# A change to a kernel

A Trainium2 kernel in Tile for eight cores. Each change is traced through the code before it is run; then its result is given, and at the end why.

## The inputs

The reference program's inputs, by name, type and shape, before any split over the cores:

~~~text
x: bfloat16 [1, 384, 384, 128]
L0_conv_norm_g: bfloat16 [128]
L0_conv_norm_b: bfloat16 [128]
L0_conv_Wl: bfloat16 [128, 128]
L0_conv_bl: bfloat16 [128]
L0_conv_Wlg: bfloat16 [128, 128]
L0_conv_blg: bfloat16 [128]
L0_conv_Wr: bfloat16 [128, 128]
L0_conv_br: bfloat16 [128]
L0_conv_Wrg: bfloat16 [128, 128]
L0_conv_brg: bfloat16 [128]
L0_conv_onorm_g: bfloat16 [128]
L0_conv_onorm_b: bfloat16 [128]
L0_conv_Wout: bfloat16 [128, 128]
L0_conv_bout: bfloat16 [128]
L0_conv_Wg: bfloat16 [128, 128]
L0_conv_bg: bfloat16 [128]
L1_conv_W_left: bfloat16 [128, 128]
L1_conv_b_left: bfloat16 [128]
L1_conv_W_right: bfloat16 [128, 128]
L1_conv_b_right: bfloat16 [128]
L1_conv_W_gate: bfloat16 [128, 128]
L1_conv_b_gate: bfloat16 [128]
L1_conv_W_eq: bfloat16 [128, 128]
L1_conv_b_eq: bfloat16 [128]
L1_conv_W_out: bfloat16 [128, 128]
L1_conv_b_out: bfloat16 [128]
L1_conv_ln_scale: bfloat16 [128]
L1_conv_ln_bias: bfloat16 [128]
~~~

## The kernel

This version passes the check below.

~~~python
import contextlib
from concourse import mybir
from concourse.kernels.custom_comms.operand import get_peer_info
from concourse.libnrt import PhysicalAddress, logical_to_physical_core_id
from concourse.masks import make_identity
BF = mybir.dt.bfloat16
F32 = mybir.dt.float32
I32 = mybir.dt.int32
ALU = mybir.AluOpType
ACT = mybir.ActivationFunctionType
GROUPS = [list(range(8))]
N = 384
C = 128
ROWS = 48
NB = 4
RB = 12
EPS = 1e-5
MAGIC = 0x5F3759DF
def input_shard_spec():
    return {"x": (None, ("core_a", "core_b", "hbm"), None, None)}
def _pa(arm, rank):
    logical = arm.logical - arm.logical % 8 + rank
    return PhysicalAddress.from_phys(logical_to_physical_core_id(logical, arm.node_id_4), node_id=arm.node_id_4)
def _moments(E, pool, st, nm, rstd, n, tag):
    def tmp(k, dt=F32):
        return pool.tile([128, n], dt, tag=tag + k, name=tag + k)
    d, m, v, i, y, t = tmp("d"), tmp("m"), tmp("v"), tmp("i", I32), tmp("y"), tmp("t")
    E.tensor_tensor(d, st[:, :, 1], st[:, :, 4], ALU.subtract)
    E.scalar_tensor_tensor(m, st[:, :, 2], EPS * C, st[:, :, 5], ALU.add, ALU.add)
    E.scalar_tensor_tensor(d, d, 0.25, d, ALU.mult, ALU.mult)
    E.scalar_tensor_tensor(v, m, 1.0 / C, d, ALU.mult, ALU.add)
    E.tensor_scalar(i, v.bitcast(I32), 1, None, ALU.logical_shift_right)
    E.tensor_scalar(y.bitcast(I32), i, -1, MAGIC, ALU.mult, ALU.add)
    if nm is not None:
        E.tensor_tensor(nm, st[:, :, 1], st[:, :, 4], ALU.add)
        E.tensor_scalar(nm, nm, -0.5, None, ALU.mult)
    for k in range(2):
        E.tensor_tensor(t, y, y, ALU.mult)
        E.scalar_tensor_tensor(t, t, -0.5, v, ALU.mult, ALU.mult)
        E.scalar_tensor_tensor(rstd if k else y, t, 1.5, y, ALU.add, ALU.mult)
def kernel(tc, ins, outs):
    nc = tc.nc
    x, out = ins["x"], outs[0]
    V, S, G, T = nc.vector, nc.scalar, nc.gpsimd, nc.tensor
    with contextlib.ExitStack() as es, contextlib.ExitStack() as es_p1:
        const = es.enter_context(tc.sbuf_pool(name="const", bufs=1))
        big = es.enter_context(tc.sbuf_pool(name="big", bufs=1))
        lrp = es.enter_context(tc.sbuf_pool(name="lrp", bufs=1))
        LB = 8 * 48 * RB * 2
        L = [lrp.tile([128, 8, 3, 16, RB], BF, name=f"L{b}", offset=b * LB) for b in range(NB)]
        Rr = big.tile([128, 48, 3, 8, NB, 4], BF, name="Rr")
        sx = const.tile([128, ROWS], F32, name="sx")
        p1 = es_p1.enter_context(tc.sbuf_pool(name="p1", bufs=2, reuse_waits="tile"))
        X = [p1.tile([128, 4, 3, 128], BF, name=f"X{k}", bufs=1) for k in range(ROWS // 4)]
        def xrow(r):
            return X[r // 4][:, r % 4]
        def load_x(k):
            nc.sync.dma_start(out=X[k].rearrange("p r s c -> p r (s c)"),
                              in_=x[0, 4 * k:4 * k + 4].rearrange("r (p s) c -> p r (s c)", s=3))
        load_x(0)
        ident = const.tile([128, 128], BF, name="ident")
        make_identity(nc, ident)
        ones = const.tile([128, 1], BF, name="ones")
        V.memset(ones, 1.0)
        Wcat = const.tile([128, 512], BF, name="Wcat")
        Wout = const.tile([128, 128], BF, name="Wout")
        Wg = const.tile([128, 128], BF, name="Wg")
        Wle = const.tile([128, 128], BF, name="Wle")
        Wgate = const.tile([128, 128], BF, name="Wgate")
        WrF = const.tile([128, 128], F32, name="WrF")
        WoC = const.tile([128, 128], BF, name="WoC")
        CC = const.tile([128, 128], BF, name="CC")
        lnsb = const.tile([128, 2, 128], BF, name="lnsb")
        vec = const.tile([128, 16], F32, name="vec")
        bo, bgx, ble, bgt, b384, bout1 = (vec[:, k:k + 1] for k in range(6))
        warm = const.tile([128, 1], BF, name="warm")
        S.activation(warm, ones, ACT.Sigmoid)
        groups = [(0, 2), (2, 6), (6, 12), (12, 24), (24, 36), (36, 48)]
        gst = {}
        def stats_rows(g, rows):
            r0, r1 = groups[g]
            if g not in gst:
                gst[g] = (p1.tile([128, 36, 6], F32, name="st"), p1.tile([128, 36], F32, name="nm"),
                          p1.tile([128, 36], F32, name="rstd"))
            for r in rows:
                for s in range(3):
                    V.bn_stats(gst[g][0][:, (r - r0) * 3 + s], xrow(r)[:, s])
            if r1 - 1 in rows:
                nt = 3 * (r1 - r0)
                st, nm, rstd = gst[g]
                _moments(V, p1, st[:, 0:nt], nm[:, 0:nt], rstd[:, 0:nt], nt, f"a{nt}_")
        stats_rows(0, range(0, 2))
        with tc.sbuf_pool(name="prep", bufs=1) as pp, tc.psum_pool(name="prepp", bufs=1) as pps:
            vrow = pp.tile([2, 128], BF, name="vrow")
            raw = pp.tile([128, 4, 128], BF, name="raw")
            brow = pp.tile([1, 4, 128], BF, name="brow")
            for k, nme in enumerate(("norm_g", "norm_b")):
                nc.scalar.dma_start(out=vrow[k:k + 1, :], in_=ins["L0_conv_" + nme][None, :])
            for k, nme in enumerate(("Wl", "Wr", "Wlg", "Wrg")):
                (nc.sync if k % 2 else nc.scalar).dma_start(out=raw[:, k], in_=ins["L0_conv_" + nme][:, :])
            for k, nme in enumerate(("bl", "br", "blg", "brg")):
                (nc.sync if k % 2 else nc.scalar).dma_start(out=brow[:, k], in_=ins["L0_conv_" + nme][None, :])
            vps = pps.tile([128, 2], BF, name="vps")
            T.transpose(vps, vrow, ident[0:2, 0:2])
            vc = pp.tile([128, 2], F32, name="vc")
            V.tensor_copy(vc, vps)
            A0 = pp.tile([128, 128], BF, name="A0")
            G.affine_select(out=A0, in_=ident, pattern=[[0, 128]], compare_op=ALU.is_gt,
                            fill=-1.0, base=127, channel_multiplier=-1)
            M = pp.tile([128, 128], BF, name="M")
            V.tensor_scalar(M, A0, vc[:, 0:1], None, ALU.mult)
            V.tensor_copy(M[:, 127:128], vc[:, 1:2])
            e127 = pp.tile([1, 128], BF, name="e127")
            V.memset(e127, 0.0)
            V.memset(e127[:, 127:128], 1.0)
            wps = pps.tile([128, 512], F32, name="wps")
            T.matmul(wps, M, raw.rearrange("c g h -> c (g h)"), start=True, stop=False)
            T.matmul(wps, e127, brow.rearrange("c g h -> c (g h)"), start=False, stop=True)
            V.tensor_copy(Wcat, wps)
        for k in range(1, ROWS // 4):
            load_x(k)
        with tc.psum_pool(name="ps1", bufs=2, reuse_waits="tile") as ps1:
            zbuf = [p1.tile([128, 6, 128], BF, name=f"z{k}", bufs=1) for k in range(4)]
            for zb in zbuf:
                G.memset(zb, 1.0)
            last = {}
            def normalise(t):
                r = 2 * t
                g = next(k for k, (a, e) in enumerate(groups) if a <= r < e)
                st, nm, rstd = gst[g]
                z = zbuf[t % 4]
                for k in range(6):
                    rr = r + k // 3
                    i = (rr - groups[g][0]) * 3 + k % 3
                    eng = V if t == 0 and k % 2 else G
                    inst = eng.tensor_scalar(z[:, k, 0:127], xrow(rr)[:, k % 3, 0:127],
                                             nm[:, i:i + 1], rstd[:, i:i + 1], ALU.add, ALU.mult)
                last[G] = inst
                if g + 1 < len(groups):
                    a, e = groups[g + 1]
                    n = (groups[g][1] - groups[g][0]) // 2
                    i = (r - groups[g][0]) // 2
                    per = -(-(e - a) // max(1, n - 1 if n > 3 else n))
                    rows = range(min(e, a + i * per), min(e, a + i * per + per))
                    if len(rows):
                        return lambda: stats_rows(g + 1, rows)
                return lambda: None
            def project(t, LRs):
                r = 2 * t
                z = zbuf[t % 4]
                zfull = ps1.tile([128, 8, 128], BF, name="zps")
                zps = zfull[:, 0:6]
                sxp = zfull[:, 6:8].rearrange("p a b -> p (a b)").bitcast(F32)
                for k in range(6):
                    T.transpose(zps[:, k], z[:, k], ident)
                for k in range(6):
                    T.matmul(sxp[:, k // 3:k // 3 + 1], xrow(r + k // 3)[:, k % 3], ones,
                             start=(k % 3 == 0), stop=(k % 3 == 2))
                zT = p1.tile([128, 6, 128], BF, name="zT")
                S.copy(zT, zps)
                V.tensor_copy(sx[:, r:r + 2], sxp[:, 0:2])
                for q in range(2):
                    rr = r + q
                    pos = (rr % RB % 3) * 4 + rr % RB // 3
                    pr = ps1.tile([128, 3, 512], F32, name="pr")
                    for k in range(3):
                        T.matmul(pr[:, k], zT[:, 3 * q + k], Wcat, start=True, stop=True)
                    sg = p1.tile([128, 3, 256], BF, name="sg")
                    last[S] = S.activation(sg, pr[:, :, 256:512], ACT.Sigmoid)
                    last[V] = V.tensor_tensor(
                        LRs[:, :, :, :, :, pos].rearrange("p l d s h -> p s (l d) h"),
                        pr[:, :, 0:256].rearrange("p s (m h) -> p s m h", h=16),
                        sg.rearrange("p s (m h) -> p s m h", h=16), ALU.mult)
            def exchange(b, LRs):
                Rt = p1.tile([128, 8, 3, 16, RB], BF, name="Rt")
                with tc.collective(replica_groups=GROUPS, shared_outs=[Rt, L[b]], sems=2) as cc:
                    inc = [cc.remote_dma_broadcast_einops(
                        dst.rearrange("p e s h r -> p e (s h r)"),
                        LRs[:, k].rearrange("p e s h r -> p e (s h r)"),
                        remote_sem=cc.sems[k], rearrange="R p S f -> S p R f")
                        for k, dst in ((1, Rt), (0, L[b]))]
                    cc.wait_inc(cc.sems[1], inc[0], acquire=[Rt])
                    cc.wait_inc(cc.sems[0], inc[1], acquire=[L[b]])
                return Rt
            def reorder(b, Rt, late):
                for sp, E in enumerate((G, V, S)):
                    with tc.issue_after(last[E].ins) if late else contextlib.nullcontext():
                        (E.copy if E is S else E.tensor_copy)(
                            Rr[:, :, sp, :, b, :],
                            Rt[:, :, :, :, sp * 4:sp * 4 + 4].rearrange("p e s h u -> p (s h) e u"))
            normalise(0)()
            Rts = {}
            for t in range(ROWS // 2):
                b = t // 6
                if t % 6 == 0:
                    LRs = p1.tile([128, 2, 8, 3, 16, RB], BF, name="LRs")
                more = normalise(t + 1) if t + 1 < ROWS // 2 else None
                project(t, LRs)
                if more:
                    more()
                if t % 6 == 5:
                    Rts[b] = exchange(b, LRs)
                if t % 6 == 4 and b:
                    reorder(b - 1, Rts[b - 1], True)
                if t == 7:
                    _late_weights(tc, nc, ps1, ins, ident, Wout, Wg, Wle, Wgate, WrF, WoC, CC, lnsb,
                                  bo, bgx, ble, bgt, b384, bout1)
            reorder(NB - 1, Rts[NB - 1], False)
        es_p1.close()
        with tc.sbuf_pool(name="p2", bufs=2, reuse_waits="tile") as p2, \
                tc.psum_pool(name="ps2", bufs=1, reuse_waits="tile") as ps2:
            crs, css, stats, xrs, subs = {}, {}, {}, {}, {}
            P = [{} for _ in range(ROWS // 2)]
            def bank2():
                return ps2.tile([128, 2, 512], F32, name="mm", bufs=3)
            def einsum_group(b, i):
                if i == 0:
                    css[b] = p2.tile([128, 8, RB, 3, 16], BF, name="cs", bufs=1)
                sp, half = i // 2, i % 2
                ep = bank2()
                for hl in range(8):
                    h = half * 8 + hl
                    for s in range(3):
                        T.matmul(ep[:, hl // 4, hl % 4 * 96:hl % 4 * 96 + 96],
                                 Rr[:, s * 16 + h, sp].rearrange("p e b u -> p (e b u)"),
                                 L[b][:, :, s, h, :], start=(s == 0), stop=(s == 2))
                for c in range(2):
                    dst = css[b][:, :, :, sp, half * 8 + c * 4:half * 8 + c * 4 + 4].rearrange("p d r l -> p (d r) l")
                    src = ep[:, c, 0:384].rearrange("p (l f) -> p f l", l=4)
                    (V.tensor_copy if (b == 0 and c) else S.copy)(dst, src)
            def core_exchange(b):
                cs = css[b]
                cr = p2.tile([128, 8, RB, 3, 16], BF, name="cr", bufs=3)
                with tc.collective(replica_groups=GROUPS, shared_outs=[cr], sems=1) as cc:
                    inc = cc.remote_dma_broadcast_einops(
                        cr.rearrange("p d r s h -> p d (r s h)"),
                        cs.rearrange("p d r s h -> p d (r s h)"),
                        remote_sem=cc.sems[0], rearrange="R p S f -> S p R f")
                    cc.wait_inc(cc.sems[0], inc, acquire=[cr])
                crs[b] = cr
                stats[b] = (p2.tile([128, RB * 3, 6], F32, name="st2"),
                            p2.tile([128, RB * 3], F32, name="nm2"),
                            p2.tile([128, RB * 3], F32, name="rstd2"))
            def core_stats(b, sub):
                st, nm, rstd = stats[b]
                for t in range(sub * 12, sub * 12 + 12):
                    V.bn_stats(st[:, t], crs[b][:, :, t // 3, t % 3, :])
                w = slice(sub * 12, sub * 12 + 12)
                _moments(V, p2, st[:, w], nm[:, w], rstd[:, w], 12, "b")
            def where(t):
                k = t // 2
                return k // 3, k % 3, t % 2
            def load(k):
                b, sub = k // 3, k % 3
                xrs[k] = p2.tile([128, 4, 3, 128], BF, name="xr", bufs=3)
                i0 = RB * b + sub
                nc.sync.dma_start(out=xrs[k].rearrange("p r s c -> p r (s c)"),
                                  in_=x[0, i0:i0 + 10:3].rearrange("r (p s) c -> p r (s c)", s=3))
            def mm(W, rhs):
                ps = bank2()
                for q in range(2):
                    T.matmul(ps[:, q, 0:N], W, rhs[:, q], start=True, stop=True)
                return ps
            def stage_a(t):
                b, sub, rp = where(t)
                d = P[t]
                xps = ps2.tile([128, 2, 3, 128], BF, name="tp", bufs=2)
                for q in range(2):
                    for s in range(3):
                        T.transpose(xps[:, q, s], xrs[t // 2][:, rp * 2 + q, s], ident)
                d["xT"] = xT = p2.tile([128, 2, N], BF, name="xT", bufs=6)
                S.activation(xT, xps.rearrange("h q s p -> h q (s p)"), ACT.Identity, bias=bout1)
                gp = mm(Wg, xT)
                d["g"] = p2.tile([128, 2, N], BF, name="g_", bufs=6)
                S.activation(d["g"], gp[:, :, 0:N], ACT.Sigmoid, bias=bgx)
            def stage_n(t):
                b, sub, rp = where(t)
                st, nm, rstd = stats[b]
                P[t]["n"] = n_ = p2.tile([128, 2, 3, 128], BF, name="n_", bufs=3)
                for q in range(2):
                    pos = sub * 4 + rp * 2 + q
                    for s in range(3):
                        i = pos * 3 + s
                        G.tensor_scalar(n_[:, q, s].rearrange("p (e h) -> p e h", e=8), crs[b][:, :, pos, s, :],
                                        nm[:, i:i + 1], rstd[:, i:i + 1], ALU.add, ALU.mult)
            def stage_b(t):
                n_ = P[t]["n"]
                nps = ps2.tile([128, 2, 3, 128], BF, name="tp", bufs=2)
                for q in range(2):
                    for s in range(3):
                        T.transpose(nps[:, q, s], n_[:, q, s], ident)
                P[t]["nT"] = p2.tile([128, 2, N], BF, name="nT")
                S.copy(P[t]["nT"], nps.rearrange("h q s p -> h q (s p)"))
            def stage_c(t):
                d = P[t]
                zo = mm(Wout, d["nT"])
                d["sz"] = p2.tile([128, 2], F32, name="sz", bufs=3)
                d["zg"] = p2.tile([128, 2, N], BF, name="zg", bufs=3)
                for q in range(2):
                    V.scalar_tensor_tensor(d["zg"][:, q], zo[:, q, 0:N], bo, d["g"][:, q], ALU.add, ALU.mult,
                                           accum_out=d["sz"][:, q:q + 1])
                d["x1"] = p2.tile([128, 2, N], BF, name="x1", bufs=3)
                V.tensor_tensor(d["x1"], d["zg"], d["xT"], ALU.add)
                b, sub, rp = where(t)
                i0 = b * RB + sub + rp * 6
                V.tensor_tensor(d["sz"], d["sz"], sx[:, i0:i0 + 4:3], ALU.add)
            def stage_d(t):
                d = P[t]
                gt = mm(Wgate, d["x1"])
                gs = p2.tile([128, 2, N], BF, name="gs")
                S.activation(gs, gt[:, :, 0:N], ACT.Sigmoid, bias=bgt)
                le = mm(Wle, d["x1"])
                rsp = le[:, 1, N:N + 2]
                T.matmul(rsp, WrF, d["sz"], start=True, stop=True)
                d["y"] = y = d["zg"]
                V.scalar_tensor_tensor(y, le[:, :, 0:N], ble, gs, ALU.add, ALU.mult)
                rs = p2.tile([128, 2], F32, name="rs")
                V.tensor_scalar(rs, rsp, b384, None, ALU.add)
                d["Wi"] = p2.tile([128, 2, 128], BF, name="Wi")
                for q in range(2):
                    V.tensor_scalar(d["Wi"][:, q], WoC, rs[:, q:q + 1], None, ALU.mult)
            def stage_e(t):
                d = P[t]
                k, rp = t // 2, t % 2
                if rp == 0:
                    subs[k] = (p2.tile([128, 2, 6, 128], BF, name="u"), p2.tile([128, 12, 6], F32, name="st3"))
                u, st = subs[k]
                fin = bank2()
                for q in range(2):
                    for s in range(3):
                        f = fin[:, q, s * 128:s * 128 + 128]
                        T.matmul(f, d["y"][:, q, s * 128:s * 128 + 128], d["Wi"][:, q], start=True, stop=False)
                        T.matmul(f, d["x1"][:, q, s * 128:s * 128 + 128], CC, start=False, stop=True)
                S.copy(u[:, rp].rearrange("p (q s) c -> p q (s c)", q=2), fin[:, :, 0:N])
                for i in range(6):
                    V.bn_stats(st[:, rp * 6 + i], u[:, rp, i])
            def stage_f(k):
                u, st = subs[k]
                rs3 = p2.tile([128, 12], F32, name="rs3")
                _moments(V, p2, st, None, rs3, 12, "f")
                subs[k] = (u, rs3, p2.tile([128, 12, 128], BF, name="o", bufs=3))
            def stage_g(k, rp):
                u, rs3, o = subs[k]
                u, rs3, o = u[:, rp], rs3[:, rp * 6:rp * 6 + 6], o[:, rp * 6:rp * 6 + 6]
                for t in range(6):
                    S.activation(u[:, t], u[:, t], ACT.Copy, scale=rs3[:, t:t + 1])
                V.tensor_tensor(u, u, lnsb[:, 0:1].to_broadcast([128, 6, 128]), ALU.mult)
                G.tensor_tensor(o, u, lnsb[:, 1:2].to_broadcast([128, 6, 128]), ALU.add)
            def send(k):
                o = subs[k][2].rearrange("p (r s) c -> p r (s c)", s=3)
                b, sub = k // 3, k % 3
                if k % 2:
                    land = lrp.tile([128, 7, 4, N], BF, name=f"land{k}", offset=0)
                else:
                    land = p2.tile([128, 7, 4, N], BF, name="land", bufs=1)
                def rows(r):
                    i0 = ROWS * r + RB * b + sub
                    return out[0, i0:i0 + 10:3].rearrange("u (p s) c -> p u (s c)", s=3)
                with tc.collective(replica_groups=GROUPS, shared_outs=[land], sems=1, stream="land",
                                   alternate_barrier_sems=True) as cc:
                    for arm in tc.SwitchCoreId([mybir.EngineType.Pool, mybir.EngineType.SP], n=128):
                        me = arm.logical % 8
                        if me == 0:
                            cc.wait_entry_barrier(synchronizes=[land])
                            total = sum(bin(get_peer_info(_pa(arm, r), arm.pa).peer_dma_mask).count("1")
                                        for r in range(1, 8))
                            cc.wait_inc(cc.sems[0], total, acquire=[land])
                            nc.sync.dma_start(out=rows(0), in_=o)
                            for r in range(1, 8):
                                nc.sync.dma_start(out=rows(r), in_=land[:, r - 1])
                        else:
                            peer = get_peer_info(arm.pa, _pa(arm, 0))
                            cc.remote_dma(land[:, me - 1], o, remote_sem=cc.sems[0],
                                          pid=peer.peer_pid, routing_id=peer.peer_routing_id,
                                          dma_engine_mask=peer.peer_dma_mask)
            LEAD = 3
            NP = ROWS // 2
            load(0)
            load(1)
            load(2)
            for i in range(6):
                einsum_group(0, i)
            core_exchange(0)
            for t in range(LEAD + 1):
                stage_a(t)
            for i in range(6):
                einsum_group(1, i)
            core_exchange(1)
            core_stats(0, 0)
            core_stats(0, 1)
            stage_n(0)
            for t in range(NP + 5):
                if 3 <= t < NP + 3:
                    stage_e(t - 3)
                if 2 <= t < NP + 2:
                    stage_d(t - 2)
                if 1 <= t < NP + 1:
                    stage_c(t - 1)
                if t < NP:
                    stage_b(t)
                if t + 1 < NP:
                    stage_n(t + 1)
                if t + LEAD + 1 < NP:
                    if t % 2 == 0 and (t + LEAD + 1) // 2 + 1 < 12 and (t + LEAD + 1) // 2 + 1 not in xrs:
                        load((t + LEAD + 1) // 2 + 1)
                    stage_a(t + LEAD + 1)
                if t < 6:
                    einsum_group(2 + t // 3, t % 3 * 2)
                    einsum_group(2 + t // 3, t % 3 * 2 + 1)
                    if t == 2:
                        core_exchange(2)
                if t == 6:
                    core_exchange(3)
                if t % 2 == 0 and t // 2 + 2 < 12:
                    core_stats((t // 2 + 2) // 3, (t // 2 + 2) % 3)
                if t >= 5 and t % 2 == 1:
                    stage_f((t - 5) // 2)
                    stage_g((t - 5) // 2, 0)
                if t >= 6 and t % 2 == 0:
                    stage_g((t - 6) // 2, 1)
                if t >= 8 and t % 2 == 0:
                    send((t - 8) // 2)
            send(11)
def _late_weights(tc, nc, pps, ins, ident, Wout, Wg, Wle, Wgate, WrF, WoC, CC, lnsb,
                  bo, bgx, ble, bgt, b384, bout1):
    V, T = nc.vector, nc.tensor
    with tc.sbuf_pool(name="prep2", bufs=1) as pp:
        cols = ("L0_conv_onorm_g", "L0_conv_onorm_b", "L0_conv_bout", "L0_conv_bg", "L1_conv_b_left",
                "L1_conv_b_right", "L1_conv_b_gate", "L1_conv_b_eq", "L1_conv_b_out")
        vrow = pp.tile([9, 128], BF, name="vrow2")
        for k, nme in enumerate(cols):
            nc.sync.dma_start(out=vrow[k:k + 1, :], in_=ins[nme][None, :])
        w5 = pp.tile([128, 7, 128], BF, name="w5")
        for k, nme in enumerate(("L0_conv_Wout", "L0_conv_Wg", "L1_conv_W_left", "L1_conv_W_eq",
                                 "L1_conv_W_gate", "L1_conv_W_out", "L1_conv_W_right")):
            nc.sync.dma_start(out=w5[:, k], in_=ins[nme][:, :])
        lnrow = pp.tile([1, 2, 128], BF, name="lnrow")
        nc.sync.dma_start(out=lnrow[:, 0], in_=ins["L1_conv_ln_scale"][None, :])
        nc.sync.dma_start(out=lnrow[:, 1], in_=ins["L1_conv_ln_bias"][None, :])
        psb = pps.tile([128, 8, 128], BF, name="zps").rearrange("p a b -> p (a b)")
        ps = psb.bitcast(F32)
        T.transpose(psb[:, 0:9], vrow, ident[0:9, 0:9])
        vb = pp.tile([128, 9], BF, name="vb")
        V.tensor_copy(vb, psb[:, 0:9])
        vc = pp.tile([128, 9], F32, name="vc2")
        V.tensor_copy(vc, vb)
        og, ob, bout0, bg0, bl1, br1, bgate1, beq1, bo1 = (vc[:, k:k + 1] for k in range(9))
        onesr = pp.tile([1, 128], BF, name="onesr")
        V.memset(onesr, 1.0)
        T.matmul(ps[:, 256:512], onesr, lnrow.rearrange("a b c -> a (b c)"), start=True, stop=True)
        V.tensor_copy(lnsb, ps[:, 256:512].rearrange("p (b c) -> p b c", b=2))
        V.tensor_scalar(Wout, w5[:, 0], og, None, ALU.mult)
        V.tensor_copy(Wg, w5[:, 1])
        V.tensor_tensor(Wle, w5[:, 2], w5[:, 3], ALU.add)
        V.tensor_copy(Wgate, w5[:, 4])
        V.tensor_copy(WrF, w5[:, 6])
        for k, (W, j) in enumerate(((w5[:, 0], 1), (Wg, 8), (Wle, 8), (Wgate, 8))):
            T.matmul(ps[:, 64 + k:65 + k], W, vb[:, j:j + 1], start=True, stop=True)
        V.tensor_tensor(bo, ps[:, 64:65], bout0, ALU.add)
        V.tensor_tensor(bgx, bg0, ps[:, 65:66], ALU.subtract)
        V.tensor_tensor(ble, bl1, beq1, ALU.add)
        V.tensor_tensor(ble, ble, ps[:, 66:67], ALU.subtract)
        V.tensor_tensor(bgt, bgate1, ps[:, 67:68], ALU.subtract)
        V.tensor_scalar(b384, br1, float(N), None, ALU.mult)
        V.tensor_copy(bout1, bo1)
        V.tensor_scalar(CC, ident, -1.0 / C, None, ALU.add)
        woT = pp.tile([128, 128], BF, name="woT")
        T.transpose(psb[:, 0:128], w5[:, 5], ident)
        V.tensor_copy(woT, psb[:, 0:128])
        T.matmul(ps[:, 128:256], woT, CC, start=True, stop=True)
        V.tensor_copy(WoC, ps[:, 128:256])
~~~

## The check

Each version is built for the chip and then run in the instruction-level simulator with its race detector on. The run must end, and the outputs must be finite and agree with the reference within bounds. A version can fail by a data race, a semaphore race, a deadlock, NaN or inf, wrong values, a read of memory that it has not written, or a refusal by the build. The simulator fills memory that was never written with NaN and refuses most reads of bytes that still belong to an earlier tile. Tile gives a tile its slot at its first write; tiles of one tag take their slots in the order in which the code first writes them, while other ready work may be reordered; a deadlock over slots is found when the kernel is built.

## Change 1, to the kernel above

~~~diff
--- before.py
+++ after.py
@@ -16,28 +16,35 @@
 RB = 12
 EPS = 1e-5
 MAGIC = 0x5F3759DF
+NZ = 6
 def input_shard_spec():
     return {"x": (None, ("core_a", "core_b", "hbm"), None, None)}
 def _pa(arm, rank):
     logical = arm.logical - arm.logical % 8 + rank
     return PhysicalAddress.from_phys(logical_to_physical_core_id(logical, arm.node_id_4), node_id=arm.node_id_4)
-def _moments(E, pool, st, nm, rstd, n, tag):
-    def tmp(k, dt=F32):
-        return pool.tile([128, n], dt, tag=tag + k, name=tag + k)
-    d, m, v, i, y, t = tmp("d"), tmp("m"), tmp("v"), tmp("i", I32), tmp("y"), tmp("t")
+def _variance(E, pool, st, v, n, tag):
+    d = pool.tile([128, n], F32, tag=tag + "d", name=tag + "d")
+    m = pool.tile([128, n], F32, tag=tag + "m", name=tag + "m")
     E.tensor_tensor(d, st[:, :, 1], st[:, :, 4], ALU.subtract)
     E.scalar_tensor_tensor(m, st[:, :, 2], EPS * C, st[:, :, 5], ALU.add, ALU.add)
     E.scalar_tensor_tensor(d, d, 0.25, d, ALU.mult, ALU.mult)
     E.scalar_tensor_tensor(v, m, 1.0 / C, d, ALU.mult, ALU.add)
+def _rsqrt(E, pool, v, rstd, n, tag):
+    i = pool.tile([128, n], I32, tag=tag + "i", name=tag + "i")
+    y = pool.tile([128, n], F32, tag=tag + "y", name=tag + "y")
+    t = pool.tile([128, n], F32, tag=tag + "t", name=tag + "t")
     E.tensor_scalar(i, v.bitcast(I32), 1, None, ALU.logical_shift_right)
     E.tensor_scalar(y.bitcast(I32), i, -1, MAGIC, ALU.mult, ALU.add)
-    if nm is not None:
-        E.tensor_tensor(nm, st[:, :, 1], st[:, :, 4], ALU.add)
-        E.tensor_scalar(nm, nm, -0.5, None, ALU.mult)
     for k in range(2):
         E.tensor_tensor(t, y, y, ALU.mult)
         E.scalar_tensor_tensor(t, t, -0.5, v, ALU.mult, ALU.mult)
         E.scalar_tensor_tensor(rstd if k else y, t, 1.5, y, ALU.add, ALU.mult)
+def _moments(E, pool, st, nm, rstd, n, tag):
+    v = pool.tile([128, n], F32, tag=tag + "v", name=tag + "v")
+    E.tensor_tensor(nm, st[:, :, 1], st[:, :, 4], ALU.add)
+    E.tensor_scalar(nm, nm, -0.5, None, ALU.mult)
+    _variance(E, pool, st, v, n, tag)
+    _rsqrt(E, pool, v, rstd, n, tag)
 def kernel(tc, ins, outs):
     nc = tc.nc
     x, out = ins["x"], outs[0]
@@ -75,21 +82,24 @@
         bo, bgx, ble, bgt, b384, bout1 = (vec[:, k:k + 1] for k in range(6))
         warm = const.tile([128, 1], BF, name="warm")
         S.activation(warm, ones, ACT.Sigmoid)
-        groups = [(0, 2), (2, 6), (6, 12), (12, 24), (24, 36), (36, 48)]
+        groups = [(0, 2), (2, 4), (4, 8), (8, 12), (12, 18), (18, 24), (24, 36), (36, 48)]
         gst = {}
-        def stats_rows(g, rows):
-            r0, r1 = groups[g]
-            if g not in gst:
-                gst[g] = (p1.tile([128, 36, 6], F32, name="st"), p1.tile([128, 36], F32, name="nm"),
-                          p1.tile([128, 36], F32, name="rstd"))
+        def group_of(r):
+            return next(k for k, (a, e) in enumerate(groups) if a <= r < e)
+        def stats_rows(rows):
             for r in rows:
+                g = group_of(r)
+                r0, r1 = groups[g]
+                if g not in gst:
+                    gst[g] = [p1.tile([128, 36] + k, F32, name=nme, bufs=3)
+                              for nme, k in (("st", [6]), ("nm", []), ("rstd", []))]
+                st, nm, rstd = gst[g]
                 for s in range(3):
-                    V.bn_stats(gst[g][0][:, (r - r0) * 3 + s], xrow(r)[:, s])
-            if r1 - 1 in rows:
-                nt = 3 * (r1 - r0)
-                st, nm, rstd = gst[g]
-                _moments(V, p1, st[:, 0:nt], nm[:, 0:nt], rstd[:, 0:nt], nt, f"a{nt}_")
-        stats_rows(0, range(0, 2))
+                    V.bn_stats(st[:, (r - r0) * 3 + s], xrow(r)[:, s])
+                if r == r1 - 1:
+                    nt = 3 * (r1 - r0)
+                    _moments(V, p1, st[:, 0:nt], nm[:, 0:nt], rstd[:, 0:nt], nt, f"a{nt}_")
+        stats_rows(range(0, 4))
         with tc.sbuf_pool(name="prep", bufs=1) as pp, tc.psum_pool(name="prepp", bufs=1) as pps:
             vrow = pp.tile([2, 128], BF, name="vrow")
             raw = pp.tile([128, 4, 128], BF, name="raw")
@@ -120,15 +130,15 @@
         for k in range(1, ROWS // 4):
             load_x(k)
         with tc.psum_pool(name="ps1", bufs=2, reuse_waits="tile") as ps1:
-            zbuf = [p1.tile([128, 6, 128], BF, name=f"z{k}", bufs=1) for k in range(4)]
+            zbuf = [p1.tile([128, 6, 128], BF, name=f"z{k}", bufs=1) for k in range(NZ)]
             for zb in zbuf:
-                G.memset(zb, 1.0)
+                G.memset(zb[:, :, 127:128], 1.0)
             last = {}
             def normalise(t):
                 r = 2 * t
-                g = next(k for k, (a, e) in enumerate(groups) if a <= r < e)
+                g = group_of(r)
                 st, nm, rstd = gst[g]
-                z = zbuf[t % 4]
+                z = zbuf[t % NZ]
                 for k in range(6):
                     rr = r + k // 3
                     i = (rr - groups[g][0]) * 3 + k % 3
@@ -136,18 +146,9 @@
                     inst = eng.tensor_scalar(z[:, k, 0:127], xrow(rr)[:, k % 3, 0:127],
                                              nm[:, i:i + 1], rstd[:, i:i + 1], ALU.add, ALU.mult)
                 last[G] = inst
-                if g + 1 < len(groups):
-                    a, e = groups[g + 1]
-                    n = (groups[g][1] - groups[g][0]) // 2
-                    i = (r - groups[g][0]) // 2
-                    per = -(-(e - a) // max(1, n - 1 if n > 3 else n))
-                    rows = range(min(e, a + i * per), min(e, a + i * per + per))
-                    if len(rows):
-                        return lambda: stats_rows(g + 1, rows)
-                return lambda: None
             def project(t, LRs):
                 r = 2 * t
-                z = zbuf[t % 4]
+                z = zbuf[t % NZ]
                 zfull = ps1.tile([128, 8, 128], BF, name="zps")
                 zps = zfull[:, 0:6]
                 sxp = zfull[:, 6:8].rearrange("p a b -> p (a b)").bitcast(F32)
@@ -188,23 +189,26 @@
                         (E.copy if E is S else E.tensor_copy)(
                             Rr[:, :, sp, :, b, :],
                             Rt[:, :, :, :, sp * 4:sp * 4 + 4].rearrange("p e s h u -> p (s h) e u"))
-            normalise(0)()
-            Rts = {}
+            normalise(0)
+            LRs, Rts = {}, {}
+            ahead = 4
             for t in range(ROWS // 2):
                 b = t // 6
                 if t % 6 == 0:
-                    LRs = p1.tile([128, 2, 8, 3, 16, RB], BF, name="LRs")
-                more = normalise(t + 1) if t + 1 < ROWS // 2 else None
-                project(t, LRs)
-                if more:
-                    more()
-                if t % 6 == 5:
-                    Rts[b] = exchange(b, LRs)
-                if t % 6 == 4 and b:
+                    LRs[b] = p1.tile([128, 2, 8, 3, 16, RB], BF, name="LRs")
+                if t + 1 < ROWS // 2:
+                    normalise(t + 1)
+                project(t, LRs[b])
+                stats_rows(range(ahead, min(ROWS, ahead + 3)))
+                ahead = min(ROWS, ahead + 3)
+                if t % 6 == 1 and b:
+                    Rts[b - 1] = exchange(b - 1, LRs[b - 1])
+                if t % 6 == 5 and b:
                     reorder(b - 1, Rts[b - 1], True)
-                if t == 7:
+                if t == 9:
                     _late_weights(tc, nc, ps1, ins, ident, Wout, Wg, Wle, Wgate, WrF, WoC, CC, lnsb,
                                   bo, bgx, ble, bgt, b384, bout1)
+            Rts[NB - 1] = exchange(NB - 1, LRs[NB - 1])
             reorder(NB - 1, Rts[NB - 1], False)
         es_p1.close()
         with tc.sbuf_pool(name="p2", bufs=2, reuse_waits="tile") as p2, \
@@ -295,15 +299,12 @@
                 d = P[t]
                 zo = mm(Wout, d["nT"])
                 d["sz"] = p2.tile([128, 2], F32, name="sz", bufs=3)
-                d["zg"] = p2.tile([128, 2, N], BF, name="zg", bufs=3)
+                d["zg"] = p2.tile([128, 2, N], BF, name="zg", bufs=6)
                 for q in range(2):
                     V.scalar_tensor_tensor(d["zg"][:, q], zo[:, q, 0:N], bo, d["g"][:, q], ALU.add, ALU.mult,
                                            accum_out=d["sz"][:, q:q + 1])
-                d["x1"] = p2.tile([128, 2, N], BF, name="x1", bufs=3)
+                d["x1"] = p2.tile([128, 2, N], BF, name="x1", bufs=6)
                 V.tensor_tensor(d["x1"], d["zg"], d["xT"], ALU.add)
-                b, sub, rp = where(t)
-                i0 = b * RB + sub + rp * 6
-                V.tensor_tensor(d["sz"], d["sz"], sx[:, i0:i0 + 4:3], ALU.add)
             def stage_d(t):
                 d = P[t]
                 gt = mm(Wgate, d["x1"])
@@ -311,43 +312,58 @@
                 S.activation(gs, gt[:, :, 0:N], ACT.Sigmoid, bias=bgt)
                 le = mm(Wle, d["x1"])
                 rsp = le[:, 1, N:N + 2]
-                T.matmul(rsp, WrF, d["sz"], start=True, stop=True)
+                b, sub, rp = where(t)
+                i0 = b * RB + sub + rp * 6
+                T.matmul(rsp, WrF, sx[:, i0:i0 + 4:3], start=True, stop=False)
+                T.matmul(rsp, WrF, d["sz"], start=False, stop=True)
                 d["y"] = y = d["zg"]
                 V.scalar_tensor_tensor(y, le[:, :, 0:N], ble, gs, ALU.add, ALU.mult)
                 rs = p2.tile([128, 2], F32, name="rs")
                 V.tensor_scalar(rs, rsp, b384, None, ALU.add)
-                d["Wi"] = p2.tile([128, 2, 128], BF, name="Wi")
+                d["Wi"] = p2.tile([128, 2, 128], BF, name="Wi", bufs=6)
                 for q in range(2):
                     V.tensor_scalar(d["Wi"][:, q], WoC, rs[:, q:q + 1], None, ALU.mult)
-            def stage_e(t):
+            def finals(t):
                 d = P[t]
-                k, rp = t // 2, t % 2
-                if rp == 0:
-                    subs[k] = (p2.tile([128, 2, 6, 128], BF, name="u"), p2.tile([128, 12, 6], F32, name="st3"))
-                u, st = subs[k]
                 fin = bank2()
                 for q in range(2):
                     for s in range(3):
                         f = fin[:, q, s * 128:s * 128 + 128]
                         T.matmul(f, d["y"][:, q, s * 128:s * 128 + 128], d["Wi"][:, q], start=True, stop=False)
                         T.matmul(f, d["x1"][:, q, s * 128:s * 128 + 128], CC, start=False, stop=True)
-                S.copy(u[:, rp].rearrange("p (q s) c -> p q (s c)", q=2), fin[:, :, 0:N])
-                for i in range(6):
-                    V.bn_stats(st[:, rp * 6 + i], u[:, rp, i])
+                return fin
+            def stage_e(t):
+                k, rp = t // 2, t % 2
+                if rp == 0:
+                    subs[k] = (p2.tile([128, 6, 6], F32, name="st3"), p2.tile([128, 6], F32, name="sq"))
+                st, sq = subs[k]
+                fin = finals(t)
+                for s in range(3):
+                    V.bn_stats(st[:, rp * 3 + s], fin[:, 0, s * 128:s * 128 + 128])
+                    junk = p2.tile([128, 128], BF, name="junk")
+                    S.activation(junk, fin[:, 1, s * 128:s * 128 + 128], ACT.Square,
+                                 accum_out=sq[:, rp * 3 + s:rp * 3 + s + 1])
             def stage_f(k):
-                u, st = subs[k]
-                rs3 = p2.tile([128, 12], F32, name="rs3")
-                _moments(V, p2, st, None, rs3, 12, "f")
-                subs[k] = (u, rs3, p2.tile([128, 12, 128], BF, name="o", bufs=3))
-            def stage_g(k, rp):
-                u, rs3, o = subs[k]
-                u, rs3, o = u[:, rp], rs3[:, rp * 6:rp * 6 + 6], o[:, rp * 6:rp * 6 + 6]
-                for t in range(6):
-                    S.activation(u[:, t], u[:, t], ACT.Copy, scale=rs3[:, t:t + 1])
-                V.tensor_tensor(u, u, lnsb[:, 0:1].to_broadcast([128, 6, 128]), ALU.mult)
-                G.tensor_tensor(o, u, lnsb[:, 1:2].to_broadcast([128, 6, 128]), ALU.add)
+                st, sq = subs[k]
+                v = p2.tile([128, 2, 6], F32, name="v3")
+                rs3 = p2.tile([128, 2, 6], F32, name="rs3")
+                _variance(V, p2, st, v[:, 0], 6, "f")
+                V.tensor_scalar(v[:, 1], sq, 1.0 / C, EPS, ALU.mult, ALU.add)
+                _rsqrt(V, p2, v.rearrange("p a b -> p (a b)"), rs3.rearrange("p a b -> p (a b)"), 12, "f")
+                subs[k] = (rs3, p2.tile([128, 12, 128], BF, name="o", bufs=3))
+            def stage_g(t):
+                rs3, o = subs[t // 2]
+                rp = t % 2
+                fin = finals(t)
+                o = o[:, rp * 6:rp * 6 + 6]
+                for q in range(2):
+                    for s in range(3):
+                        S.activation(o[:, q * 3 + s], fin[:, q, s * 128:s * 128 + 128], ACT.Copy,
+                                     scale=rs3[:, q, rp * 3 + s:rp * 3 + s + 1])
+                G.tensor_tensor(o, o, lnsb[:, 0:1].to_broadcast([128, 6, 128]), ALU.mult)
+                G.tensor_tensor(o, o, lnsb[:, 1:2].to_broadcast([128, 6, 128]), ALU.add)
             def send(k):
-                o = subs[k][2].rearrange("p (r s) c -> p r (s c)", s=3)
+                o = subs[k][1].rearrange("p (r s) c -> p r (s c)", s=3)
                 b, sub = k // 3, k % 3
                 if k % 2:
                     land = lrp.tile([128, 7, 4, N], BF, name=f"land{k}", offset=0)
@@ -415,9 +431,9 @@
                     core_stats((t // 2 + 2) // 3, (t // 2 + 2) % 3)
                 if t >= 5 and t % 2 == 1:
                     stage_f((t - 5) // 2)
-                    stage_g((t - 5) // 2, 0)
+                    stage_g(t - 5)
                 if t >= 6 and t % 2 == 0:
-                    stage_g((t - 6) // 2, 1)
+                    stage_g(t - 5)
                 if t >= 8 and t % 2 == 0:
                     send((t - 8) // 2)
             send(11)
~~~

### Trace

1. The diff, in order.
   - `_moments` is split into `_variance` (tags d, m) and `_rsqrt` (i, y, t), with v supplied by the caller.
   - `groups` becomes eight ranges. `st`, `nm`, `rstd` get `bufs=3`, and `stats_rows` takes rows only. The prologue covers rows 0 to 3.
   - `zbuf` grows to six, and only column 127 is set to 1.
   - `normalise` no longer returns stats work. The loop calls `stats_rows` three rows at a time from `ahead = 4`, after `project`.
   - `exchange` moves to t%6==1, `reorder` to t%6==5, late weights to t=9.
   - `zg`, `x1` and `Wi` get `bufs=6`. The `sx` add becomes an extra matmul.
   - `stage_e` takes statistics straight from PSUM. `stage_f` gives `rs3` as [128,2,6]. `stage_g` recomputes `fin` and scales from PSUM.

2. `_moments` split. `v` is written by `_variance` before `_rsqrt` reads it, and `nm` is formed from the same columns 1 and 4. The arithmetic is unchanged. The one caller that passed `None` for nm is `stage_f`, which now calls the two halves itself.

3. zbuf. `normalise` writes columns 0:127 and the memset writes 127:128, so all 128 columns that `T.transpose(zps[:, k], z[:, k], ident)` reads are written. Nothing stays NaN here. With `t % NZ`, tile t+6 reuses tile t long after project(t).

4. Statistics schedule, run by hand. Does every group have its `nm` and `rstd` before `normalise` reads them?
   - Prologue: `stats_rows(range(0, 4))` ends groups 0 (rows 0,1) and 1 (rows 2,3), with `_moments` called at r=1 and r=3. X[0] holds these rows.
   - `normalise(0)`: r=0, group 0, ready.
   - t=0: `normalise(1)`: r=2, group 1, ready. After `project`, `stats_rows(range(4, 7))` takes rows 4, 5, 6. Row 4 creates `gst[2]`. Group 2 is (4, 8), so `if r == r1 - 1` needs r=7: no `_moments` yet. `ahead` becomes 7.
   - t=1: `if t + 1 < ROWS // 2: normalise(t + 1)` comes before `stats_rows`. `normalise(2)` has r=4, `group_of(4)` is 2, `st, nm, rstd = gst[2]` succeeds since the entry exists, and six `tensor_scalar` on G take `nm[:, i:i + 1], rstd[:, i:i + 1]` with i=0..5.
   - Only later in t=1 does `stats_rows(range(7, 10))` reach row 7 and call `_moments(... nm[:, 0:12], rstd[:, 0:12] ...)`.

   So the reads of group 2's `nm` and `rstd` precede, in code order, any write to those tiles.

5. Could something else have written these bytes under that name? `gst[2]` holds fresh tiles from `p1.tile(... bufs=3)`; group 2 is the third of the tag, so its slot held no earlier group's data. The tracked dependencies follow the order in which instructions are issued in the code, so a read placed ahead of its write becomes write-after-read, and nothing makes G wait for the later `_moments`. The removed lambdas are what did this before: they spread group g+1's rows over group g so that the last was done before `normalise` reached it. The Python raises no KeyError, because row 4 created the entry at t=0. The instruction reads memory that has not been written.

6. Other groups, by the same count; by the end of iteration t, rows below 7+3t are done.
   - Group 3 (to row 11) is needed at t=3: rows below 13 are done after t=2.
   - Group 4 (to 17) is needed at t=5: below 19 after t=4.
   - Group 5 (to 23) at t=8: below 28 after t=7.
   - Group 6 (to 35) at t=11: below 37 after t=10.
   - Group 7 (to 47) at t=17: all done.

   Only group 2 is short, by a single row. Slots: group 3's row 8 is taken at t=1 after group 0's last read, group 4's row 12 at t=2 after group 1's, so three slots suffice.

7. Exchange. `LRs` has two slots; LRs[b+1] is first written at t=6b+6, and exchange(b-1), which frees the needed slot, is issued at t=6b+1. `reorder(b-1)` follows at 6b+5. `Rt` is double-buffered, with its reader before the next use but one. Order holds.

8. `stage_d`: `rsp` is le's bank 1, columns 384:386. The first matmul has start=True, the second start=False, so it adds. By the Trainium skill's PSUM page, the start clears only bits, not data, so the finished columns 0:384 survive. `sx` columns reach at most 44 and 47 of 48. Both operands are fp32.

9. `stage_e`, `f`, `g`. V reads fin's bank 0 and S bank 1, so these readers do not collide. `sq` columns and `st` entries are all filled at rp 0 and 1 before `stage_f`: tiles 2k and 2k+1 at t=2k+3 and 2k+4, `stage_f(k)` at 2k+5. `stage_g(t-5)` runs tiles 0 to 23, the last at t=28. Tile j's `zg` is written at t=j+1 and last read at j+5, when j+4 has been written: five live of six. PSUM is 3×2 banks for `mm` plus 2 for `tp`, eight. G works on `o` in SBUF only.

10. Space in phase two, with 32-byte rounding. const 4160, Rr 36864 and lrp 36864 give 77888. p2's large tiles: seven of 9216 (64512), cr 27648, n_ 4608, nT, gs and Wi 9216, land 21504, together 127488. Small tiles come to about 4960. The sum, 210336, is under 208 KiB (212992), though by only 2656 bytes, so a builder's own reservation could matter; none is printed.

11. Weighing. The read in step 4 is certain on every schedule and comes at the second trip of the main loop. It would surface as a read of unwritten `nm`/`rstd` bytes. A build check for a tile used before its first write, or NaN flowing through z, are the less likely faces of the same fault. The forecast is a read of never-written memory.

Verdict before the run: it reads memory that it has not written, or goes out of bounds (chance of passing: 4 in 100).

### Result

The version read memory that it had not written, or went out of bounds.

~~~text
concourse.bass_interp.WorkerFailure: Worker process crashed during simulation: 1 (exit code 1), 2 (exit code 1), 3 (exit code 1), 4 (exit code 1), 5 (exit code 1), 6 (exit code 1), 7 (exit code 1), 8 (exit code 1)
Worker 1 raised RuntimeError: Attempt to read data for sbuf tensor nm_311 (id: 73) accessed memory that's uninitialized
(The other workers' errors are in this exception's `raised`, and on stderr.)
~~~

## Trying a fix

Step 4 found this. The message's nm_311 is the tile that group 2, rows 4 to 7, is given; normalise(2) reads it at t=1 before row 7 triggers _moments. Splitting groups at row 6 completes each part in time; prologue row 4 would need X[1], loaded later.

~~~diff
--- before.py
+++ after.py
@@ -83,5 +83,5 @@
         warm = const.tile([128, 1], BF, name="warm")
         S.activation(warm, ones, ACT.Sigmoid)
-        groups = [(0, 2), (2, 4), (4, 8), (8, 12), (12, 18), (18, 24), (24, 36), (36, 48)]
+        groups = [(0, 2), (2, 4), (4, 6), (6, 8), (8, 12), (12, 18), (18, 24), (24, 36), (36, 48)]
         gst = {}
         def group_of(r):
~~~

Rows 4 and 5 finish at t=0, before normalise(2); rows 6 and 7 at t=1, before normalise(3); later groups keep their margins. With nine groups on three slots, each new group starts after the last normalise of the group three earlier. The temporaries add no tag size. The untested risk is phase two, where the PSUM statistics and bf16 scaling could hide a second fault. Chance of passing: 83 in 100.

The patched version passed the check.

The pass confirms that completing rows 4 and 5 as their own group cures the fault, and that nothing it hid fails the check; the patched version was not run on a chip. The rate of three rows and the three slots per tag stay. It gives up the four-row group (4, 8): one more `_moments` call, 14 more Vector instructions. The printed statistics schedule shows no other group to mend.

## Why change 1 failed

Dependencies are tracked in the order in which the code issues instructions, so a read issued ahead of its tile's first write gets no wait for that write. The rule comes from how Tile orders accesses, and the three slots of the tag do not bear on it.

In the first kernel `normalise` returned a lambda that spread the next group's rows over the current one, so its last row preceded the first use.

A chip would be harmed: rows 4 and 5 would be normalised with whatever bytes SBUF held in place of `nm` and `rstd`. This follows from the order in the code; neither version was run on a chip.

The trace in hindsight. Steps 4 and 5 decided it and hold, and so does the count in step 6 that leaves group 2 alone short by one row. Step 10's doubt about a builder's own reservation is settled by the result: the failing version built and reached the simulator. The patched version adds a group but no tag and no slot. Step 11's alternatives, a build check or NaN, did not occur first. The trace named no second fault, and the passing run shows none.

To carry over. When per-group statistics are moved from work tied to each group to a fixed row rate, count for every group whether its last row, which triggers the derived values, is issued before the first use. The existence of the tile entry shows only that the group was started.
